# Transformer layer: windowed sink attention with latent keys, ternary feed-forward network

A Trainium2 kernel in raw Bass, and a series of changes to it. Each change is traced through the code, then its result is given.

The kernel runs one transformer layer over four batches as a software pipeline: `schedule` issues four `body` rounds on every engine plus the loop over the middle batches, and a round does the front half of batch `b + 1` beside the back half of batch `b`. PE does all products and transposes into three two-bank PSUM slots, `ring`, taken in rotation, and into the single banks `acc` and `aux`. ACT and DVE evacuate them as high and low halves, Pool does elementwise work in SBUF, and SP loads residuals and stores results. Each step of a batch increments a semaphore counted per batch, and `wait` and `wait_before` turn a batch number into a target. In the opening round (`front` without `back`) the ternary weights are also transposed through `acc` and `aux`; in the last round (`back` without `front`) the feed-forward product uses ring slots that the front half no longer needs.

## The inputs

The reference program's inputs, by name, type and shape:

~~~text
L0_attn_x: float32 [4, 256, 256]
L0_attn_Wq: float32 [256, 256]
L0_attn_Wkv_down: float32 [64, 256]
L0_attn_Wk_up: float32 [256, 64]
L0_attn_Wv_up: float32 [256, 64]
L0_attn_Wo: float32 [256, 256]
L0_ffn_w_fc: float32 [1024, 256]
L0_ffn_w_proj: float32 [256, 1024]
~~~

## The kernel

This version passes the check below. Parts that the changes do not touch are left out, as marked.

~~~python
import concourse.bass as bass
from concourse import mybir
from contextlib import ExitStack
B, T, C, L, H, F = 4, 256, 256, 64, 16, 1024
HD = C // H
P = 128
WINDOW, SINK = 64, 4
TT_ = T // P
CC = C // P
FC = F // P
G = 4
NT = H // G
BLK = 64
VW = HD + 1
QB = 128.0
LN_EPS, FFN_EPS = 1e-5, 1e-6
BIAS_ROWS = BLK + 2 * H + SINK
MASKED = -(2.0 ** 100)
NORM = 2.0 ** 8
KV_SCALE = 2.0 ** -6
LEAST = 2.0 ** -32
def layer_kernel(nc, x, wq, wkv, wku, wvu, wo, wfc, wproj, c_idf, c_idh, c_idb, c_mask0, c_mask1,
# ... lines 23 to 25 left out
    ALU = mybir.AluOpType
    ACT = mybir.ActivationFunctionType
    AX = mybir.AxisListType
    ctx = ExitStack()
    with ctx:
        def sb(name, shape, dt):
            return ctx.enter_context(nc.sbuf_tensor(name, shape, dt))
        def sem(name):
            return ctx.enter_context(nc.semaphore(name))
# ... lines 35 to 103 left out
        Q = sb("Q", [P, NT, T], fp16)
        KH = sb("KH", [P, NT, T], fp16)
        KL = sb("KL", [P, NT, T], fp16)
        BDH = sb("BDH", [P, NT, P], fp16)
        BDL = sb("BDL", [P, NT, P], fp16)
        VH = sb("VH", [P, 3, H, VW], fp16)
        VL = sb("VL", [P, 3, H, VW], fp16)
        vs32 = sb("vs32", [H * SINK, H, HD], fp32)
        VSH = sb("VSH", [H * SINK, H, VW], fp16)
        VSL = sb("VSL", [H * SINK, H, VW], fp16)
# ... lines 114 to 118 left out
        EH = sb("EH", [P, G, NT, T], fp16)
        EL = sb("EL", [P, G, NT, T], fp16)
        ES32 = sb("ES32", [H * SINK, T], fp32)
        ESH = sb("ESH", [H * SINK, T], fp16)
        ESL = sb("ESL", [H * SINK, T], fp16)
# ... lines 124 to 145 left out
        ring = [ctx.enter_context(nc.psum_tensor(f"ring{i}", [P, 2, 512], fp32)) for i in range(3)]
        aux = ctx.enter_context(nc.psum_tensor("aux", [P, 512], fp32))
        acc = ctx.enter_context(nc.psum_tensor("acc", [P, 512], fp32))
        ps_wq, ps_wku, ps_wvu = ring[0][:, 0, :], ring[0][0:L, 1, 0:C], ring[0][0:L, 1, C:2 * C]
        ps_wkv, ps_wo = ring[1][:, 0, 0:CC * L], ring[1][:, 1, :]
        def stage(name, per):
            return sem(name), per, 0
        primed = []
        def primed_stage(name, per):
            primed.append(sem(name))
            return primed[-1], per, 1
# ... lines 157 to 159 left out
        N_SET = 8
        N_CONST = 16 * 11
# ... lines 162 to 183 left out
        DF, DB = 7, 10
        dve_f = stage("dve_f", DF); dve_b = stage("dve_b", DB)
        def wait(eng, st, b, k=None):
            s, per, start = st
            v = b * per + (per if k is None else k) + start
            if not isinstance(v, int) or v > start:
                eng.wait_ge(s, v)
        def wait_before(eng, st, b):
            wait(eng, st, b, 0)
        def wait_apart(eng, st, b, k=None):
            wait(eng, st, b, k)
            if not isinstance(b, int):
                eng.sem_inc(passed, 1)
        x_v = x.rearrange("b (i p) c -> b p i c", p=P)
        out_v = out.rearrange("b (i p) c -> b p i c", p=P)
        USES = (
# ... lines 200 to 207 left out
        NU = len(USES)
        assert NU % 3 == 0
        AT = {(n, i): u for u, (n, i, _) in enumerate(USES)}
        def take(eng, name, i, b, back, front):
            u = AT[(name, i)]
            v, cur = u, True
            while True:
# ... lines 215 to 227 left out
                for st, k in USES[v][2]:
                    if cur:
                        wait(eng, st, b + 1 if is_front else b, k)
                    elif is_front:
                        wait(eng, st, b, k)
# ... lines 233 to 235 left out
            return ring[u % 3]
        def hidden_slot(i, front):
            return ring[AT[("t2T", i)] % 3] if front else ring[AT[("p2", 1 + i)] % 3]
        def ffn_bank(front):
            return acc if front else ring[AT[("p2", 3)] % 3][:, 0, :]
        def schedule(eng, body):
            body(-2, False, False, True)
            body(-1, False, True, True)
            with eng.Fori(0, B - 2) as b:
                body(b, True, True, True)
            body(B - 2, True, True, False)
            body(B - 1, True, False, False)
        block = ctx.enter_context(nc.Block())
        @block.sync
        def _(sp):
# ... lines 251 to 256 left out
            for dst, src in ((rowlo, c_rowlo), (gmask, c_gmask), (vsmask, c_vsmask), (idh, c_idh), (VSH, c_vsones),
                             (idb, c_idb), (mask0, c_mask0), (mask1, c_mask1), (msink, c_msink), (mov, c_mov),
                             (bias, c_bias)):
                view = dst[:].bitcast(mybir.dt.uint16) if dst.dtype == bf16 else dst[:]
                sp.dma_start(view, src).then_inc(ld_const, 16)
            def body(b, back, front, rows):
                if back:
                    wait_before(sp, xa_ok, b)
                    sp.dma_start(xres[:], x_v[b]).then_inc(ld_res[0], 16)
                    wait(sp, o_ok, b)
                    sp.dma_start(out_v[b], ob[:]).then_inc(st_out[0], 16)
            schedule(sp, body)
            wait(sp, st_out, B - 1)
        @block.gpsimd
        def _(pool):
# ... lines 272 to 277 left out
            def norms():
                pool.wait_ge(bounds, 1)
                nc.gpsimd.tensor_tensor(rsq[:], sq[:], neghalf[:], ALU.pow).then_inc(pool_pro, 1)
                pool.wait_ge(pool_pro, 1)
                nc.gpsimd.tensor_tensor(root[:], sq[:], rsq[:], ALU.mult).then_inc(roots, 1)
            def low_half(b, r):
# ... lines 284 to 289 left out
                nc.gpsimd.tensor_tensor(EL[at].rearrange("p g t q -> p g (t q)"), E32[:, r],
                                        EH[at].rearrange("p g t q -> p g (t q)"), ALU.subtract).then_inc(el_ok[0], 1)
            def body(b, back, front, rows):
                f = b + 1
                n = b + 2
# ... lines 295 to 346 left out
                if back:
                    wait(pool, ffn_ok, b)
                    wait(pool, ld_res, b)
                    nc.gpsimd.tensor_tensor(xff[:], ffn[:], xres[:], ALU.add).then_inc(xa_ok[0], 1)
                if back and front:
                    wait(pool, xa_ok, b)
                    wait(pool, att_ok, b)
                    wait_before(pool, st_out, b)
                    nc.gpsimd.tensor_tensor(ob[:], att[:], xff[:], ALU.add).then_inc(o_ok[0], 1)
            schedule(pool, body)
        @block.scalar
        def _(act):
# ... lines 359 to 361 left out
            for n, w in enumerate((wq_r, wkv_r, wku_r, wvu_r, wo_r)):
# ... lines 363 to 366 left out
                flat = w[:].rearrange("p a k -> p (a k)") if len(w.shape) == 3 else w[:]
                nc.scalar.activation(junk[0:rows, n, 0:flat.shape[1]], flat, ACT.Square, accum_out=wsq[0:rows, n, 0:1]).then_inc(w_sq, 1)
            wait(act, xn_ok, 0)
            act.dma_start(xin[:], x_v[1]).then_inc(ld_x[0], 16)
            act.wait_ge(scales, 1)
            act.wait_ge(w_tr, 2)
            nc.scalar.activation(wkvT[:, 0], ps_wkv.rearrange("p (c l) -> p c l", c=CC), ACT.Copy, scale=sc[:, 1:2]).then_inc(w_ev, 1)
            for c in range(CC):
                nc.scalar.activation(wqT[:, 0, c, :, :, :], ps_wq[:, c * C:(c + 1) * C].rearrange("p (h e) -> p h e", h=H).unsqueeze(2).to_broadcast([P, H, 2, HD]),
                                     ACT.Copy, scale=sc[:, 0:1]).then_inc(w_ev, 1)
            act.wait_ge(w_tr, 3)
            nc.scalar.activation(woT[:, 0], ps_wo.rearrange("p (c k) -> p c k", c=CC), ACT.Copy, scale=sc[:, 4:5]).then_inc(w_ev, 1)
            def up_weights():
                nc.scalar.activation(wkT[:, 0], ps_wku.rearrange("p (h e) -> p h e", h=H).unsqueeze(2).to_broadcast([L, H, 2, HD]),
                                     ACT.Copy, scale=sc[0:L, 2:3]).then_inc(w_ev, 1)
                nc.scalar.activation(wvT[:, 0], ps_wvu, ACT.Copy, scale=sc[0:L, 3:4]).then_inc(w_ev, 1)
            def body(b, back, front, rows):
                f = b + 1
                def exponentials(r):
# ... lines 386 to 389 left out
                    if r == 0:
                        wait_before(act, el_ok, b)
                    nc.scalar.activation(E32[:, r], src[:], ACT.Exp, scale=un[:, 0:1]).then_inc(ex[0], 1)
                    nc.scalar.activation(EH[at].rearrange("p g t q -> p g (t q)"), src[:], ACT.Exp, scale=un[:, 0:1]).then_inc(exh[0], 1)
                if back and rows:
                    wait(act, xn_ok, b + 1)
# ... lines 396 to 404 left out
                if front:
                    wait(act, tr_x, f)
                    src = ring[AT[("f_tr", 0)] % 3]
                    if back:
                        wait(act, mm_q, b)
                    nc.scalar.activation(xhT[:], src[:, 0, :].rearrange("p (c t) -> p c t", c=CC), ACT.Copy).then_inc(xh_ok[0], 1)
                    if back:
                        wait(act, fc, b)
                    nc.scalar.activation(thT[:], src[:, 1, :].rearrange("p (c t) -> p c t", c=CC), ACT.Copy).then_inc(th_ok[0], 1)
                    if not back:
                        up_weights()
                if back:
                    wait(act, s2s, b)
                    wait_before(act, pv, b)
                    for e in (ES32, ESH):
                        nc.scalar.activation(e[:], aux[0:H * SINK, 0:T], ACT.Exp, scale=un[0:H * SINK, 0:1]).then_inc(exs[0], 1)
                    exponentials(0)
                    exponentials(1)
                if back:
                    exponentials(2)
                if front:
                    wait(act, mm_lat, f)
                    if back:
                        wait(act, mm_v, b)
                    nc.scalar.activation(latH[:], aux[0:L, 0:T], ACT.Copy).then_inc(lath_ok[0], 1)
                    nc.scalar.activation(latSH[:], aux[0:L, 0:SINK].unsqueeze(1).to_broadcast([L, H, SINK]),
                                         ACT.Copy).then_inc(lath_ok[0], 1)
# ... lines 432 to 435 left out
                if front:
                    wait(act, mm_q, f)
                    if back:
                        wait(act, q_ok, b)
                    nc.scalar.activation(qh[:], ring[AT[("f_q", 0)] % 3][:].rearrange("p a n -> p (a n)"), ACT.Copy).then_inc(qh_ok[0], 1)
                    wait(act, mm_k, f)
                    if back:
# ... lines 443 to 445 left out
                def hidden_high(i):
                    wait(act, tr_h, b, i + 1)
                    if i == 0:
                        wait_before(act, pr, b)
                    nc.scalar.activation(t2h[:, i].rearrange("p k n -> p (k n)"), hidden_slot(i, front)[:].rearrange("p a n -> p (a n)"),
                                         ACT.Copy).then_inc(t2h_ok[0], 1)
                if back:
                    hidden_high(0)
# ... lines 454 to 470 left out
                def transposed_high():
                    wait(act, tr_y, b)
                    wait_before(act, mm_wo, b)
                    nc.scalar.activation(yhT[:], aux[:].rearrange("p (c t) -> p c t", c=CC), ACT.Copy).then_inc(yh_ok[0], 1)
                def ffn_scaled(i):
                    wait(act, pr, b, i + 1)
                    wait(act, a2_ok, b, i + 1)
                    if i == 0:
                        wait_before(act, xa_ok, b)
                    nc.scalar.activation(ffn[:, i, :], ffn_bank(front)[:, i * C:(i + 1) * C], ACT.Copy, scale=a2[:, i:i + 1]).then_inc(ffn_ok[0], 1)
                if back and front:
                    transposed_high()
                    wait(act, pr, b)
                    ffn_scaled(0)
                    ffn_scaled(1)
                elif back:
                    wait(act, pr, b)
                    ffn_scaled(0)
                    ffn_scaled(1)
                    transposed_high()
                if back and rows:
                    n = b + 2
                    wait(act, gxq_ok, n)
                    wait(act, tr_x, f)
                    for i in range(TT_):
                        nc.scalar.activation(txs[:, i, :], cx[:, i, :], ACT.Copy, scale=gxq[:, i:i + 1]).then_inc(tx_ok[0], 1)
                if back and front:
                    wait(act, mm_wo, b)
                    wait_before(act, o_ok, b)
                    nc.scalar.activation(att[:], aux[:].rearrange("p (i c) -> p i c", i=TT_), ACT.Copy, scale=un[:, 1:2]).then_inc(att_ok[0], 1)
            def weights():
                act.wait_ge(ld_wf, 16)
                for c in range(FC):
                    nc.scalar.activation(tern[:, 0, c * C:(c + 1) * C], wfc_r[:, c, :], ACT.Abs,
                                         accum_out=wsum[:, 0, c:c + 1]).then_inc(w_abs, 1)
            def weights_transposed():
                for c, src in enumerate((acc[:], aux[:])):
                    act.wait_ge(w_tr, 4 + c)
                    nc.scalar.activation(fcT[:, c, :], src.bitcast(fp16), ACT.Copy).then_inc(w_ev, 1)
                for j, src in enumerate((acc[:], aux[:])):
                    act.wait_ge(w_tr, 6 + j)
                    nc.scalar.activation(prT[:, 4 * j:4 * j + 4, :], src.bitcast(fp16).rearrange("p (k c) -> p k c", k=4),
                                         ACT.Copy).then_inc(w_ev, 1)
            schedule(act, body)
        @block.vector
        def _(dve):
            def flat(t):
                return t.rearrange("p a n -> p (a n)")
            pro = [0]
            def did_pro(ins):
                pro[0] += 1
                ins.then_inc(dve_pro, 1)
            def settle_pro():
                dve.wait_ge(dve_pro, pro[0])
            def squared_norms():
                dve.wait_ge(w_sqtot, 1)
                nc.vector.tensor_scalar(sq[:], acc[:, 0:10].rearrange("p (a c) -> p a c", a=5)[:, :, 0], LEAST, None, ALU.max).then_inc(bounds, 1)
            def scale_factors():
                dve.wait_ge(roots, 1)
# ... lines 530 to 534 left out
            def weight_low_halves(up):
                def low(ev, k, lo, src, hi):
                    dve.wait_ge(w_ev, ev)
                    nc.vector.scalar_tensor_tensor(out=lo, in0=src, scalar=sc[0:src.shape[0], k:k + 1], in1=hi,
                                                   op0=ALU.mult, op1=ALU.subtract).then_inc(w_lo, 1)
# ... lines 540 to 549 left out
            def weights():
                dve.wait_ge(w_tot, 1)
                did_pro(nc.vector.tensor_reduce(out=gam[:], in_=acc[:, 0:2 * FC].rearrange("p (a c) -> p a c", a=2), axis=AX.X, op=ALU.add))
                settle_pro()
                nc.vector.tensor_scalar(gam128[:], gam[:], 1.0 / (F * C * QB), None, ALU.mult).then_inc(means, 1)
                did_pro(nc.vector.tensor_scalar(thr[:], gam[:], 1.0 / (F * C), FFN_EPS, ALU.mult, ALU.add))
                settle_pro()
                nc.vector.tensor_scalar(nthr[:], thr[:], -0.5, None, ALU.mult).then_inc(w_thr, 1)
                nc.vector.tensor_scalar(thr[:], thr[:], 0.5, None, ALU.mult).then_inc(w_thr, 1)
            def weight_sums():
                dve.wait_ge(ld_wp, 16)
                nc.vector.tensor_reduce(out=wsum[:, 1, :], in_=flat(wpr_r).rearrange("p (a k) -> p a k", k=C), axis=AX.X, op=ALU.add,
                                        apply_absolute_value=True).then_inc(w_abs, 1)
            def ternary(n):
                w = flat((wfc_r, wpr_r)[n])
                if n == 0:
                    did_pro(nc.vector.tensor_scalar(neg_t[:, n], w, nthr[:, n:n + 1], None, ALU.is_lt))
                    settle_pro()
                    dve.wait_ge(w_thr, 2)
                else:
                    dve.wait_ge(w_neg, 1)
                nc.vector.scalar_tensor_tensor(out=tern[:, n], in0=w, scalar=thr[:, n:n + 1], in1=neg_t[:, n],
                                               op0=ALU.is_gt, op1=ALU.subtract).then_inc(w_tern, 1)
            def body(b, back, front, rows):
                f = b + 1
                steps = {"f": 0, "b": 0}
                def did(ins, w):
                    steps[w] += 1
                    ins.then_inc((dve_f if w == "f" else dve_b)[0], 1)
                def settle(w, how=wait):
                    how(dve, dve_f if w == "f" else dve_b, b + 2 if w == "f" else b, steps[w])
                def maxima(r):
                    wait(dve, s1, f, r + 1)
                    src = ring[AT[("f_p1", r)] % 3]
                    if r < 2:
                        nc.vector.tensor_reduce(out=mx[:, 0, 8 * r:8 * r + 8], in_=src[:].rearrange("p a (t k) -> p (a t) k", t=NT),
                                                axis=AX.X, op=ALU.max).then_inc(red1[0], 1)
                    else:
                        gp, tp = divmod(r - 2, 2)
                        o = mx[:, 1, :].rearrange("p (g t) -> p g t", g=G)[:, 2 * gp:2 * gp + 2, 2 * tp:2 * tp + 2]
                        nc.vector.tensor_reduce(out=o, in_=src[:, :, 0:2 * (T - BLK)].rearrange("p a (t k) -> p a t k", t=2),
                                                axis=AX.X, op=ALU.max).then_inc(red1[0], 1)
# ... lines 592 to 599 left out
                def row_norm():
# ... lines 601 to 614 left out
                    nc.vector.tensor_scalar(nmx[:], mv2[:, :, 0], -1.0, None, ALU.mult).then_inc(nmx_ok[0], 1)
                def row_scale():
                    if back:
                        wait(dve, cx_ok, n)
                    else:
                        for i in range(TT_):
                            nc.vector.tensor_scalar(cx[:, i, :], xn[:, i, :], mv2[:, i, 0:1], None, ALU.subtract).then_inc(cx_ok[0], 1)
                        wait(dve, cx_ok, n)
                    if front:
                        wait(dve, pool_f, b + 1)
                    for i in range(TT_):
                        nc.vector.tensor_reduce(out=gx[:, i:i + 1], in_=cx[:, i, :], axis=AX.X, op=ALU.max,
                                                apply_absolute_value=True).then_inc(gx_ok[0], 1)
                    wait(dve, gx_ok, n)
                    did(nc.vector.reciprocal(gxr[:], gx[:]), "f")
                    settle("f")
                    nc.vector.tensor_scalar(gxq[:], gxr[:], QB, None, ALU.mult).then_inc(gxq_ok[0], 1)
                    if not back:
                        wait(dve, gxq_ok, n)
                        for i in range(TT_):
                            nc.vector.tensor_scalar(txs[:, i, :], cx[:, i, :], gxq[:, i:i + 1], None, ALU.mult).then_inc(tx_ok[0], 1)
                if back:
                    wait(dve, mT, b)
                    wait_before(dve, s2s, b)
                    nc.vector.tensor_copy(mov[BLK:BLK + 2 * H, :], aux[BLK:BLK + 2 * H, 0:T // 2].bitcast(bf16)).then_inc(mT_ok[0], 1)
                if not (back or front):
                    row_stats()
# ... lines 642 to 646 left out
                def hidden_centred(i):
                    wait(dve, gelu, b, i + 1)
                    for j in range(2):
                        did(nc.vector.bn_stats(sth[:, i, j, :], gl[:, i, 512 * j:512 * j + 512]), "b")
                    settle("b", wait_apart)
                    did(nc.vector.bn_aggr(mvh[:, i, :], flat(sth[:, i])), "b")
                    settle("b")
                    nc.vector.tensor_scalar(ch[:, i, :], gl[:, i, :], mvh[:, i, 0:1], None, ALU.subtract).then_inc(ch_ok[0], 1)
                def hidden_scaled(i):
                    wait(dve, ch_ok, b, i + 1)
                    if i == 0:
                        wait_before(dve, a2_ok, b)
                    nc.vector.tensor_reduce(out=gh[:, i:i + 1], in_=ch[:, i, :], axis=AX.X, op=ALU.max,
                                            apply_absolute_value=True).then_inc(gh_ok[0], 1)
                    wait(dve, gh_ok, b, i + 1)
                    did(nc.vector.reciprocal(ghr[:, i:i + 1], gh[:, i:i + 1]), "b")
                    settle("b")
                    nc.vector.tensor_scalar(t2s[:, i, :], ch[:, i, :], ghr[:, i:i + 1], QB, ALU.mult, ALU.mult).then_inc(t2[0], 1)
                def hidden_low(i):
                    wait(dve, t2h_ok, b, i + 1)
                    nc.vector.tensor_tensor(t2l[:, i].rearrange("p k n -> p (k n)"), hidden_slot(i, front)[:].rearrange("p a n -> p (a n)"),
                                            t2h[:, i].rearrange("p k n -> p (k n)"), ALU.subtract).then_inc(t2l_ok[0], 1)
                if back:
                    hidden_centred(0)
                if front:
                    wait(dve, tr_x, f)
                    src = ring[AT[("f_tr", 0)] % 3]
                    wait(dve, xh_ok, f)
                    nc.vector.tensor_tensor(xlT[:], src[:, 0, :].rearrange("p (c t) -> p c t", c=CC), xhT[:], ALU.subtract).then_inc(xl_ok[0], 1)
                    wait(dve, th_ok, f)
                    nc.vector.tensor_tensor(tlT[:], src[:, 1, :].rearrange("p (c t) -> p c t", c=CC), thT[:], ALU.subtract).then_inc(tl_ok[0], 1)
                if front and not back:
                    weight_low_halves(up=True)
                if back:
                    hidden_scaled(0)
                if rows and (front or back):
                    row_stats()
                if front and not back:
# ... lines 685 to 689 left out
                if front:
                    wait(dve, mm_lat, f)
                    wait(dve, lath_ok, f)
                    nc.vector.tensor_tensor(latL[:], aux[0:L, 0:T], latH[:], ALU.subtract).then_inc(latl_ok[0], 1)
                    nc.vector.tensor_tensor(latSL[:], aux[0:L, 0:SINK].unsqueeze(1).to_broadcast([L, H, SINK]), latSH[:], ALU.subtract).then_inc(latl_ok[0], 1)
                if rows and (front or back):
                    row_norm()
                if front and not back:
                    weights()
                if front:
# ... lines 700 to 703 left out
                    nc.vector.scalar_tensor_tensor(out=flat(Q), in0=qh[:], scalar=rowlo[:, 0:1],
                                                   in1=ring[AT[("f_q", 0)] % 3][:].rearrange("p a n -> p (a n)"),
                                                   op0=ALU.mult, op1=ALU.add).then_inc(q_ok[0], 1)
                    wait(dve, kh_ok, f)
                    nc.vector.scalar_tensor_tensor(out=flat(KL), in0=ring[AT[("f_k", 0)] % 3][:].rearrange("p a n -> p (a n)"), scalar=KV_SCALE,
                                                   in1=flat(KH), op0=ALU.mult, op1=ALU.subtract).then_inc(kl_ok[0], 1)
                    wait(dve, kl_ok, f)
                    for d, s in ((BDH, KH), (BDL, KL)):
                        o = flat(d).rearrange("p (t n) -> p t n", t=NT)
                        o = bass.AP(o.tensor, o.offset, [o.ap[0], [P + SINK, NT], [NT * SINK, G], [1, SINK]])
                        nc.vector.tensor_tensor(o, s[:, :, 0:SINK].unsqueeze(2).to_broadcast([P, NT, G, SINK]),
                                                gmask[:].unsqueeze(1).unsqueeze(3).to_broadcast([P, NT, G, SINK]), ALU.mult).then_inc(bd_ok[0], 1)
                    if not back:
                        ternary(0)
                if back:
                    hidden_low(0)
                if back and not front:
                    hidden_low(1)
                if back:
                    for i in range(TT_):
                        wait(dve, pv, b, i + 1)
                        o = (acc if i == 0 else aux)[:, 0:H * VW].rearrange("p (h d) -> p h d", h=H)
                        did(nc.vector.reciprocal(rden[:, i, :], o[:, :, HD]), "b")
                        settle("b")
                        if i == 0:
                            wait_before(dve, tr_y, b)
                        nc.vector.tensor_tensor(y[:, i, :].rearrange("p (h d) -> p h d", h=H), o[:, :, 0:HD],
                                                rden[:, i, :].unsqueeze(2).to_broadcast([P, H, HD]), ALU.mult).then_inc(y_ok[0], 1)
                if back and front:
                    hidden_low(1)
                if front:
                    wait(dve, vh_ok, f)
                    nc.vector.scalar_tensor_tensor(out=VL[:, :, :, 0:HD], in0=ring[AT[("f_v", 0)] % 3][:].rearrange("p a n -> p (a n)")[:, 0:3 * C]
                                                   .rearrange("p (j h d) -> p j h d", j=3, h=H), scalar=KV_SCALE, in1=VH[:, :, :, 0:HD],
                                                   op0=ALU.mult, op1=ALU.subtract).then_inc(v_ok[0], 1)
                    wait(dve, mm_v, f)
                    nc.vector.scalar_tensor_tensor(out=vs32[:], in0=ring[AT[("f_v", 0)] % 3][0:H * SINK, 1, C:2 * C].rearrange("p (h d) -> p h d", h=H), scalar=KV_SCALE,
                                                   in1=vsmask[:].unsqueeze(2).to_broadcast([H * SINK, H, HD]), op0=ALU.mult, op1=ALU.mult).then_inc(vs_ok[0], 1)
                if back:
                    wait(dve, yh_ok, b)
                    wait_before(dve, mm_wo, b)
                    nc.vector.tensor_tensor(ylT[:], aux[:].rearrange("p (c t) -> p c t", c=CC), yhT[:], ALU.subtract).then_inc(yl_ok[0], 1)
                if rows and back:
                    row_scale()
                if front:
                    for r in range(3):
                        maxima(r)
                    if not back:
                        ternary(1)
                if front:
                    for r in range(3, 6):
                        if rows and not back and r == 5:
                            row_scale()
                        maxima(r)
                    nc.vector.tensor_reduce(out=flat(smx), in_=ring[AT[("f_p1", 5)] % 3][:, 0, 512 - TT_ * H * SINK:512].rearrange("p (h s) -> p h s", s=SINK),
                                            axis=AX.X, op=ALU.max).then_inc(red1s[0], 1)
                    wait(dve, red1, f)
                    wait(dve, red1s, f)
                    nc.vector.tensor_tensor(flat(mm), flat(mx), flat(smx), ALU.max).then_inc(mm_ok[0], 1)
                    wait(dve, mm_ok, f)
                    if back:
                        wait(dve, mT, b)
                    nc.vector.tensor_scalar(mhl[:, :, 0, :], mm[:], -1.0, None, ALU.mult).then_inc(m_ok[0], 1)
                    wait(dve, m_ok, f, 1)
                    nc.vector.scalar_tensor_tensor(out=mhl[:, :, 1, :], in0=mm[:], scalar=-1.0, in1=mhl[:, :, 0, :],
                                                   op0=ALU.mult, op1=ALU.subtract).then_inc(m_ok[0], 1)
                if back and not front:
                    wait(dve, mm_wo, b)
                    wait(dve, xa_ok, b)
                    wait_before(dve, st_out, b)
                    nc.vector.scalar_tensor_tensor(out=ob[:], in0=aux[:].rearrange("p (i c) -> p i c", i=TT_), scalar=un[:, 1:2],
                                                   in1=xff[:], op0=ALU.mult, op1=ALU.add).then_inc(o_ok[0], 1)
                assert not rows or steps["f"] == DF, steps
                assert not back or steps["b"] == DB, steps
            schedule(dve, body)
        @block.tensor
        def _(pe):
            def flat(t):
                return t.rearrange("p a n -> p (a n)")
            pe.wait_ge(ld_id, 16)
            pe.wait_ge(ld_w[0], 16)
            for c in range(CC):
# ... lines 786 to 801 left out
            pe.wait_ge(w_sq, 5)
            nc.tensor.matmul(acc[:, 0:10], ones[:], flat(wsq), start=True, stop=True).then_inc(w_sqtot, 1)
            N_EV, N_LO = 6, 9
            HALVES = ((0, 0), (0, 1), (1, 0))
            def weight_totals():
                pe.wait_ge(w_abs, FC + 1)
                pe.wait_ge(bounds, 1)
                nc.tensor.matmul(acc[:, 0:2 * FC], ones[:], flat(wsum), start=True, stop=True).then_inc(w_tot, 1)
            def first_ternary():
                pe.wait_ge(w_tern, 1)
                pe.wait_ge(means, 1)
                wait(pe, latl_ok, 0)
                for c, dst in enumerate((acc[:], aux[:])):
                    for k in range(FC):
                        last = nc.tensor.transpose(dst.bitcast(fp16)[:, k * P:(k + 1) * P],
                                                   tern[:, 0, k * C + c * P:k * C + (c + 1) * P], idh[:])
                    last.then_inc(w_tr, 1)
            def second_ternary():
                pe.wait_ge(w_tern, 2)
                for j, dst in enumerate((acc[:], aux[:])):
                    pe.wait_ge(w_ev, N_EV + 1 + j)
                    for k in range(4):
                        for c in range(CC):
                            last = nc.tensor.transpose(dst.bitcast(fp16)[:, k * C + c * P:k * C + (c + 1) * P],
                                                       tern[:, 1, c * F + (4 * j + k) * P:c * F + (4 * j + k + 1) * P], idh[:])
                    last.then_inc(w_tr, 1)
            def body(b, back, front, rows):
                f = b + 1
                def slot(name, i=0):
                    return take(pe, name, i, b, back, front)
                def fc_tile(i):
                    if i == 0:
                        wait(pe, th_ok, b); wait(pe, tl_ok, b)
                    s = slot("fc", i)
                    for n in range(2):
                        for m, (c, src) in enumerate([(c, src) for src in (thT, tlT) for c in range(CC)]):
                            last = nc.tensor.matmul(s[:, n, :], src[:, c, i * P:(i + 1) * P], fcT[:, c, 512 * n:512 * n + 512],
                                                    start=(m == 0), stop=(m == 2 * CC - 1))
                    last.then_inc(fc[0], 1)
# ... lines 841 to 848 left out
                def window_scores(r):
                    if r == 0:
                        if not back:
                            pe.wait_ge(ld_const, N_CONST)
                        wait(pe, q_ok, f)
                        wait(pe, kh_ok, f)
                    s = slot("f_p1", r)
                    q0, k0, heads, mask = (0, 0, range(NT), mask0) if r < 2 else (P, BLK, range(2 * (r % 2), 2 * (r % 2) + 2), mask1)
                    n, gp = mask.shape[1], (r if r < 2 else (r - 2) // 2)
                    for a in range(2):
                        nc.tensor.matmul(s[:, a, 0:n * len(heads)].rearrange("p (t k) -> p t k", t=len(heads)), idb[:],
                                         mask[:].unsqueeze(1).to_broadcast([P, len(heads), n]), start=True, stop=False, skip_group_check=True)
                    for j, t in enumerate(heads):
                        for a in range(2):
                            g = 32 * (2 * gp + a)
                            last = nc.tensor.matmul(s[:, a, n * j:n * j + n], Q[g:g + 32, t, q0:q0 + P], KH[g:g + 32, t, k0:k0 + n],
                                                    start=False, stop=True, skip_group_check=True)
                    if r == 5:
                        last = sink_scores(s[:, 0, 512 - TT_ * H * SINK:512])
                    last.then_inc(s1[0], 1)
# ... lines 869 to 945 left out
                def k_products():
# ... lines 947 to 956 left out
                    last.then_inc(mm_k[0], 1)
                def hidden_transposed(i):
                    wait(pe, t2, b, i + 1)
                    if front:
                        slot("t2T", i)
                    else:
                        wait(pe, exh, b, 2 + i)
                    s = hidden_slot(i, front)
                    for k in range(FC):
                        last = nc.tensor.transpose(s[:, k // 4, (k % 4) * P:(k % 4 + 1) * P], t2s[:, i, k * P:(k + 1) * P], idf[:])
                    last.then_inc(tr_h[0], 1)
                def second_product(i):
                    wait(pe, t2h_ok, b, i + 1)
                    wait(pe, t2l_ok, b, i + 1)
                    o = ffn_bank(front)
                    if not front:
                        wait(pe, exh, b)
                    for k in range(FC):
                        for src in (t2h, t2l):
                            last = nc.tensor.matmul(o[:, i * C:(i + 1) * C], src[:, i, k, :], prT[:, k, :],
                                                    start=(k == 0 and src is t2h), stop=(k == FC - 1 and src is t2l), skip_group_check=True)
                    last.then_inc(pr[0], 1)
                def values(probs, probs_sink, parts_v, first):
                    for i, o in ((0, acc), (1, aux)):
                        for n, (_, vsink) in enumerate(parts_v):
                            nc.tensor.matmul(o[:, 0:H * VW], probs_sink[:, i * P:(i + 1) * P], vsink[:].rearrange("p h d -> p (h d)"),
                                             start=(first and n == 0), stop=False, skip_group_check=True)
                        for h in range(H):
                            t, g = divmod(h, G)
                            parts = ((0, P, 0, 0),) if i == 0 else ((0, BLK, P, 1), (BLK, BLK, P + BLK, 2))
                            for p0, m, q0, v in parts:
                                for w, _ in parts_v:
                                    last = nc.tensor.matmul(o[p0:p0 + m, h * VW:(h + 1) * VW], probs[:, g, t, q0:q0 + m], w[:, v, h, :],
                                                            start=False, stop=not first, skip_group_check=True)
                        if not first:
                            last.then_inc(pv[0], 1)
                if front:
                    q_products()
                    k_products()
                    if not back:
                        weight_totals()
                if back:
                    hidden_transposed(0)
                    if not front:
                        hidden_transposed(1)
                    wait(pe, vs_ok, b)
                    wait(pe, exs, b)
                    wait(pe, exh, b)
                    wait_before(pe, ffn_ok, b)
                    if front:
                        wait(pe, latl_ok, f)
                    values(EH, ESH, ((VH, VSH), (VL, VSL)), True)
                    if front:
                        hidden_transposed(1)
                    else:
                        second_product(0)
                        second_product(1)
                    wait(pe, els, b)
                    wait(pe, el_ok, b)
                    values(EL, ESL, ((VH, VSH),), False)
                if front:
                    s = slot("f_v")
                    for j in range(3):
                        for n, (l_half, w_half) in enumerate(HALVES):
                            last = nc.tensor.matmul(s[:, j // 2, (j % 2) * C:(j % 2 + 1) * C], (latH, latL)[l_half][:, BLK * j:BLK * j + P],
                                                    wvT[:, w_half], start=(n == 0), stop=(n == 2), skip_group_check=True)
                    for n, (l_half, w_half) in enumerate(HALVES):
                        last = nc.tensor.matmul(s[0:H * SINK, 1, C:2 * C], (latSH, latSL)[l_half][:].rearrange("p h s -> p (h s)"), wvT[:, w_half],
                                                start=(n == 0), stop=(n == 2), skip_group_check=True)
                    last.then_inc(mm_v[0], 1)
                if back:
                    wait(pe, y_ok, b)
                    for c in range(CC):
                        for i in range(TT_):
                            last = nc.tensor.transpose(aux[:, c * T + i * P:c * T + (i + 1) * P], y[:, i, c * P:(c + 1) * P], idf[:])
                    last.then_inc(tr_y[0], 1)
                for i in range(TT_):
                    if back and front:
                        second_product(i)
                    if i == 1 and back:
                        wait(pe, yh_ok, b)
                        wait(pe, yl_ok, b)
                        for j in range(TT_):
                            for n, (y_half, w_half) in enumerate(HALVES):
                                for c in range(CC):
                                    last = nc.tensor.matmul(aux[:, j * C:(j + 1) * C], (yhT, ylT)[y_half][:, c, j * P:(j + 1) * P], woT[:, w_half, c, :],
                                                            start=(n == 0 and c == 0), stop=(n == 2 and c == CC - 1), skip_group_check=True)
                        last.then_inc(mm_wo[0], 1)
                    if front:
                        for r in range(3 * i, 3 * i + 3):
                            window_scores(r)
                            if not back and r == 2:
                                first_ternary()
                            if not back and r == 4:
                                second_ternary()
                if front and not back:
                    pe.wait_ge(w_ev, N_EV + 4)
            schedule(pe, body)
def shape_constants():
    import numpy as np
    def bf16_bits(a):
        return (np.ascontiguousarray(a, np.float32).view(np.uint32) >> 16).astype(np.uint16)
    k = {}
    k["c_idf"] = np.eye(P, dtype=np.float32)
    k["c_idh"] = np.eye(P, dtype=np.float16)
    k["c_idb"] = bf16_bits(np.eye(P))
    q, j = np.arange(T)[:, None], np.arange(T)[None, :]
    band = (j <= q) & (j >= q - (WINDOW - 1))
    mask = np.where(band, 0.0, MASKED)
    k["c_mask0"] = bf16_bits(mask[0:P, 0:P])
    k["c_mask1"] = bf16_bits(mask[P:T, BLK:T])
    sink = np.where(np.arange(SINK)[None, :] <= q - WINDOW, 0.0, MASKED)
    k["c_msink"] = bf16_bits(np.tile(sink[0:P], (1, H)))
    bias = np.zeros((BIAS_ROWS, 2 * H + 1, P), np.float32)
    for hm in range(H):
        bias[0:BLK, hm] = mask[0:BLK, 0:P]
        bias[0:BLK, H + hm] = mask[BLK:P, 0:P]
        for n in (hm, H + hm):
            bias[BLK + hm, n] = bias[BLK + H + hm, n] = 1.0
        bias[BLK + hm, 2 * H, hm * SINK:(hm + 1) * SINK] = 1.0
        bias[BLK + H + hm, 2 * H, hm * SINK:(hm + 1) * SINK] = 1.0
        for s in range(SINK):
            bias[BLK + 2 * H + s, 2 * H, hm * SINK + s] = MASKED
    k["c_bias"] = bf16_bits(bias)
    mov = np.zeros((BIAS_ROWS, T), np.float32)
    mov[0:BLK] = np.tile(np.eye(BLK), (1, T // BLK))
    mov[BLK + 2 * H:] = (sink != 0).T
    k["c_mov"] = bf16_bits(mov)
    p = np.arange(P)
    k["c_rowlo"] = -((p % 32) >= HD).astype(np.float32)[:, None]
    k["c_gmask"] = (p[:, None] // 32 == np.arange(G)[None, :]).astype(np.float32)
    hm = np.arange(H * SINK) // SINK
    own = ((hm % NT) * G + hm // NT)[:, None] == np.arange(H)[None, :]
    k["c_vsmask"] = own.astype(np.float32)
    k["c_vsones"] = np.zeros((H * SINK, H, VW), np.float16)
    k["c_vsones"][:, :, HD] = own
    return k
_INS = ["L0_attn_x", "L0_attn_Wq", "L0_attn_Wkv_down", "L0_attn_Wk_up", "L0_attn_Wv_up", "L0_attn_Wo",
        "L0_ffn_w_fc", "L0_ffn_w_proj"]
def kernel(**inputs):
# ... lines 1097 to 1102 left out
    for name, a in {**given, **shape_constants()}.items():
        arrays[f"in_{name}"] = a
        args.append(nc.dram_tensor(f"in_{name}", a.shape, mybir.dt.from_np(a.dtype), kind="ExternalInput").ap())
    args.append(nc.dram_tensor("out_0", (B, T, C), mybir.dt.float32, kind="ExternalOutput").ap())
# ... lines 1107 to 1110 left out
~~~

## The check

Each version is built for the chip and then run in the instruction-level simulator with its race detector on. The run must end, and the outputs must be finite and agree with the reference within bounds. A version can fail by a data race (a PSUM bank conflict among them), a semaphore race, a deadlock, NaN or inf, wrong values, a read of memory that it has not written, or a refusal by the build. The simulator fills memory that was never written with NaN and refuses most reads of bytes that still belong to an earlier tile.

## Change 1, to the kernel above

~~~diff
--- before.py
+++ after.py
@@ -484,7 +484,6 @@
                     ffn_scaled(0)
                     ffn_scaled(1)
                 elif back:
-                    wait(act, pr, b)
                     ffn_scaled(0)
                     ffn_scaled(1)
                     transposed_high()
@@ -752,8 +751,6 @@
                         ternary(1)
                 if front:
                     for r in range(3, 6):
-                        if rows and not back and r == 5:
-                            row_scale()
                         maxima(r)
                     nc.vector.tensor_reduce(out=flat(smx), in_=ring[AT[("f_p1", 5)] % 3][:, 0, 512 - TT_ * H * SINK:512].rearrange("p (h s) -> p h s", s=SINK),
                                             axis=AX.X, op=ALU.max).then_inc(red1s[0], 1)
@@ -773,6 +770,8 @@
                     wait_before(dve, st_out, b)
                     nc.vector.scalar_tensor_tensor(out=ob[:], in0=aux[:].rearrange("p (i c) -> p i c", i=TT_), scalar=un[:, 1:2],
                                                    in1=xff[:], op0=ALU.mult, op1=ALU.add).then_inc(o_ok[0], 1)
+                if rows and front and not back:
+                    row_scale()
                 assert not rows or steps["f"] == DF, steps
                 assert not back or steps["b"] == DB, steps
             schedule(dve, body)
@@ -825,6 +824,7 @@
                             last = nc.tensor.transpose(dst.bitcast(fp16)[:, k * C + c * P:k * C + (c + 1) * P],
                                                        tern[:, 1, c * F + (4 * j + k) * P:c * F + (4 * j + k + 1) * P], idh[:])
                     last.then_inc(w_tr, 1)
+                pe.wait_ge(w_ev, N_EV + 4)
             def body(b, back, front, rows):
                 f = b + 1
                 def slot(name, i=0):
@@ -1045,12 +1045,10 @@
                     if front:
                         for r in range(3 * i, 3 * i + 3):
                             window_scores(r)
-                            if not back and r == 2:
-                                first_ternary()
-                            if not back and r == 4:
-                                second_ternary()
+                    if front and not back and i == 0:
+                        first_ternary()
                 if front and not back:
-                    pe.wait_ge(w_ev, N_EV + 4)
+                    second_ternary()
             schedule(pe, body)
 def shape_constants():
     import numpy as np
~~~

The change drops ACT's full `pr` wait before `ffn_scaled` in the last round, moves the opening round's `row_scale` to the end of the DVE body, and runs `second_ternary`, now with the `w_ev` wait, after every `window_scores`. Two things are to be checked: whether ACT reads `ffn_bank` only while PE is not writing that bank, and whether the reordered `w_tern`, `w_tr` and `w_ev` waits can all be met.

In the last round `ffn_bank` is `ring[AT[("p2", 3)] % 3][:, 0, :]`, 512 fp32 columns, which is one 2 KiB bank. PE fills columns 0 to 255 in `second_product(0)` and columns 256 to 511 in `second_product(1)` directly after it, with one `pr` increment each. ACT now enters `ffn_scaled(0)` with `wait(act, pr, b, i + 1)`, which asks for the first of the two. Its other waits, `a2_ok` and the earlier batches' `xa_ok`, concern `a2` and the reuse of `ffn`, not these matmuls.

ACT can therefore read columns 0 to 255 while PE writes columns 256 to 511. The Trainium skill's page "PSUM — Partial Sum Buffer" says that two engines on one bank and quadrant collide even at disjoint columns, and that nothing arbitrates.

The weight waits can be met. `first_ternary` raises `w_tr` from 3 to 5, the `fcT` copies raise `w_ev` from 6 to 8, `second_ternary` raises `w_tr` to 7, and the `prT` copies bring `w_ev` to 10. The shared bank remains unordered.

Verdict: it fails with a data race.

Result: the version failed with a data race.

~~~text
PsumBankConflict: PSUM bank conflict (core 0): Activation READ(ring0) and the earlier PE WRITE(ring0) both use PSUM bank 0, partitions 0-31, and nothing orders them: the earlier instruction is PE instruction #1918 and engine Activation is only synchronized with PE instructions through #1902. Two engines may not access one 2048-byte PSUM bank within the same 32-partition quadrant at the same time, reads included and whether or not their bytes overlap (here partitions 0-127 on PE and 0-127 on Activation): the bank is one single-ported RAM per partition and the hardware does not arbitrate. On trn2 the NEFF runs to completion and NRT reports TRAINIUM_NC_ERROR_TYPE_PSUM_COLLISION (NRT_EXEC_COMPLETED_WITH_ERR, code 1004), a colliding read can return corrupted data and a colliding Activation or DVE write is mostly dropped; measured for every pairing of a PE write, an Activation read or write and a DVE read or write in one block, clean across quadrants and across banks. Order the two with a semaphore wait, or put them on different banks. (neuron-cc's scheduler fences such pairs, in a pass concourse does not run; Tile serializes the accesses to each PSUM bank.)
[cut]
~~~

## Change 2, to the kernel above

~~~diff
--- before.py
+++ after.py
@@ -997,8 +997,6 @@
                         weight_totals()
                 if back:
                     hidden_transposed(0)
-                    if not front:
-                        hidden_transposed(1)
                     wait(pe, vs_ok, b)
                     wait(pe, exs, b)
                     wait(pe, exh, b)
@@ -1006,11 +1004,7 @@
                     if front:
                         wait(pe, latl_ok, f)
                     values(EH, ESH, ((VH, VSH), (VL, VSL)), True)
-                    if front:
-                        hidden_transposed(1)
-                    else:
-                        second_product(0)
-                        second_product(1)
+                    hidden_transposed(1)
                     wait(pe, els, b)
                     wait(pe, el_ok, b)
                     values(EL, ESL, ((VH, VSH),), False)
~~~

The change gives the last round the same PE order as the others around the two `values` calls, with `hidden_transposed(1)` between them and no `second_product` calls there. Two things are to be checked: whether `hidden_transposed(1)` is issued before anything PE waits on depends on its `tr_h`, and whether `pr` still reaches the count that `ffn_scaled` waits for in the last round.

Ahead of `hidden_transposed(1)` PE now waits for `vs_ok`, `exs`, `exh` and `wait_before(pe, ffn_ok, b)`. `vs_ok` of batch 3 comes from the previous round's front half, `exs` and `exh` count exponentials, and the `ffn_ok` wait asks only for batches 0 to 2. The call still precedes `els`, `el_ok` and the second `values`, so `hidden_low(1)`, ahead of DVE's `pv` loop, is served. This place holds.

Beyond its starting count, `pr` is incremented only in `second_product`, twice per batch. The tail calls it under `if back and front:`, which is False for batch 3, and the removed branch held the only other calls. Batches 0 to 2 add six beyond the starting count; `wait(act, pr, b)` for batch 3 needs eight.

ACT parks there, in front of `transposed_high()`, so `yh_ok` misses its fourth increment. PE stops at `wait(pe, yh_ok, b)`, DVE stops on the same semaphore before `ylT`, Pool waits for `ffn_ok` and SP for `o_ok`. PE has no `pr` increment left to issue, so ACT's wait is never met.

Verdict: it deadlocks.

Result: the version deadlocked.

~~~text
DeadlockException: Deadlock detected!
simulate(): machine quiescent with 5 timeline(s) still parked — deadlock:
  The program has branches, so an instruction said to be still to come may never run.
  Core 0: ACT is stuck at I-634 (EventSemaphore, just before kernel.py:480): pr (Sem188) is 7 and must be >= 9. Everything found on this core that adds to it has run; PE I-2417 (Matmult, kernel.py:976) is the last in program order.
  Core 0: DVE is stuck at I-1121 (EventSemaphore, just before kernel.py:745): yh_ok (Sem177) is 3 and must be >= 4. ACT I-642 (Activation, kernel.py:474) would add 1, but comes 6 instructions after I-634, where ACT is stuck.
[cut]
~~~

## Change 3, to the kernel above

~~~diff
--- before.py
+++ after.py
@@ -1024,6 +1024,8 @@
                         last = nc.tensor.matmul(s[0:H * SINK, 1, C:2 * C], (latSH, latSL)[l_half][:].rearrange("p h s -> p (h s)"), wvT[:, w_half],
                                                 start=(n == 0), stop=(n == 2), skip_group_check=True)
                     last.then_inc(mm_v[0], 1)
+                if front and not back:
+                    first_ternary()
                 if back:
                     wait(pe, y_ok, b)
                     for c in range(CC):
@@ -1031,8 +1033,14 @@
                             last = nc.tensor.transpose(aux[:, c * T + i * P:c * T + (i + 1) * P], y[:, i, c * P:(c + 1) * P], idf[:])
                     last.then_inc(tr_y[0], 1)
                 for i in range(TT_):
-                    if back and front:
-                        second_product(i)
+                    if back:
+                        wait(pe, t2h_ok, b, i + 1)
+                        wait(pe, t2l_ok, b, i + 1)
+                        for k in range(FC):
+                            for src in (t2h, t2l):
+                                last = nc.tensor.matmul(acc[:, i * C:(i + 1) * C], src[:, i, k, :], prT[:, k, :],
+                                                        start=(k == 0 and src is t2h), stop=(k == FC - 1 and src is t2l), skip_group_check=True)
+                        last.then_inc(pr[0], 1)
                     if i == 1 and back:
                         wait(pe, yh_ok, b)
                         wait(pe, yl_ok, b)
@@ -1045,12 +1053,8 @@
                     if front:
                         for r in range(3 * i, 3 * i + 3):
                             window_scores(r)
-                            if not back and r == 2:
-                                first_ternary()
-                            if not back and r == 4:
-                                second_ternary()
                 if front and not back:
-                    pe.wait_ge(w_ev, N_EV + 4)
+                    second_ternary()
             schedule(pe, body)
 def shape_constants():
     import numpy as np
~~~

The change moves `first_ternary` ahead of the window scores and `second_ternary` behind them, removes the closing `w_ev` wait, and adds an inline second product into `acc` for every back round. Two things are to be checked: whether `acc` and `aux` are rewritten only after ACT has copied them into `prT`, and whether `pr` and `ffn_bank` give `ffn_scaled` finished sums in the last round.

`second_ternary` transposes into `acc` and then `aux`, raising `w_tr` to 6 and 7. Its own waits ask for `w_ev` 7 and 8, the two `fcT` copies. ACT then reads `acc` and `aux` into `prT` and reports `w_ev` 9 and 10. With `pe.wait_ge(w_ev, N_EV + 4)` removed, no printed PE line waits for those counts, and `second_ternary` is now the end of PE's opening round.

The next round opens `aux` with the transposed maxima, which DVE copies from `aux[BLK:BLK + 2 * H, 0:T // 2]` after `mT`. Their source `mhl` is finished by DVE behind `s1`, `red1` and `mm_ok`, none of which follows ACT's `prT` copy. PE can write partitions 64 to 95 of `aux` while ACT still reads all 128 partitions of that bank.

The second place holds. In the last round `second_product(0)` and `second_product(1)` still fill `ffn_bank` and supply the two `pr` increments awaited; the inline pair comes later and writes only `acc`. The reuse of `aux` is what has no order.

Verdict: it fails with a data race.

Result: the version failed with a data race.

~~~text
PsumBankConflict: PSUM bank conflict (core 0): PE WRITE(aux) and the earlier Activation READ(aux) both use PSUM bank 6, partitions 64-95, and nothing orders them: the earlier instruction is Activation instruction #34 and engine PE is only synchronized with Activation instructions through #32. Two engines may not access one 2048-byte PSUM bank within the same 32-partition quadrant at the same time, reads included and whether or not their bytes overlap (here partitions 0-127 on Activation and 64-95 on PE): the bank is one single-ported RAM per partition and the hardware does not arbitrate. On trn2 the NEFF runs to completion and NRT reports TRAINIUM_NC_ERROR_TYPE_PSUM_COLLISION (NRT_EXEC_COMPLETED_WITH_ERR, code 1004), a colliding read can return corrupted data and a colliding Activation or DVE write is mostly dropped; measured for every pairing of a PE write, an Activation read or write and a DVE read or write in one block, clean across quadrants and across banks. Order the two with a semaphore wait, or put them on different banks. (neuron-cc's scheduler fences such pairs, in a pass concourse does not run; Tile serializes the accesses to each PSUM bank.)
[cut]
~~~

## Change 4, to the kernel above

~~~diff
--- before.py
+++ after.py
@@ -752,8 +752,6 @@
                         ternary(1)
                 if front:
                     for r in range(3, 6):
-                        if rows and not back and r == 5:
-                            row_scale()
                         maxima(r)
                     nc.vector.tensor_reduce(out=flat(smx), in_=ring[AT[("f_p1", 5)] % 3][:, 0, 512 - TT_ * H * SINK:512].rearrange("p (h s) -> p h s", s=SINK),
                                             axis=AX.X, op=ALU.max).then_inc(red1s[0], 1)
@@ -773,6 +771,8 @@
                     wait_before(dve, st_out, b)
                     nc.vector.scalar_tensor_tensor(out=ob[:], in0=aux[:].rearrange("p (i c) -> p i c", i=TT_), scalar=un[:, 1:2],
                                                    in1=xff[:], op0=ALU.mult, op1=ALU.add).then_inc(o_ok[0], 1)
+                if rows and front and not back:
+                    row_scale()
                 assert not rows or steps["f"] == DF, steps
                 assert not back or steps["b"] == DB, steps
             schedule(dve, body)
@@ -825,6 +825,7 @@
                             last = nc.tensor.transpose(dst.bitcast(fp16)[:, k * C + c * P:k * C + (c + 1) * P],
                                                        tern[:, 1, c * F + (4 * j + k) * P:c * F + (4 * j + k + 1) * P], idh[:])
                     last.then_inc(w_tr, 1)
+                pe.wait_ge(w_ev, N_EV + 4)
             def body(b, back, front, rows):
                 f = b + 1
                 def slot(name, i=0):
@@ -1024,6 +1025,8 @@
                         last = nc.tensor.matmul(s[0:H * SINK, 1, C:2 * C], (latSH, latSL)[l_half][:].rearrange("p h s -> p (h s)"), wvT[:, w_half],
                                                 start=(n == 0), stop=(n == 2), skip_group_check=True)
                     last.then_inc(mm_v[0], 1)
+                if front and not back:
+                    first_ternary()
                 if back:
                     wait(pe, y_ok, b)
                     for c in range(CC):
@@ -1031,8 +1034,14 @@
                             last = nc.tensor.transpose(aux[:, c * T + i * P:c * T + (i + 1) * P], y[:, i, c * P:(c + 1) * P], idf[:])
                     last.then_inc(tr_y[0], 1)
                 for i in range(TT_):
-                    if back and front:
-                        second_product(i)
+                    if back:
+                        wait(pe, t2h_ok, b, i + 1)
+                        wait(pe, t2l_ok, b, i + 1)
+                        for k in range(FC):
+                            for src in (t2h, t2l):
+                                last = nc.tensor.matmul(acc[:, i * C:(i + 1) * C], src[:, i, k, :], prT[:, k, :],
+                                                        start=(k == 0 and src is t2h), stop=(k == FC - 1 and src is t2l), skip_group_check=True)
+                        last.then_inc(pr[0], 1)
                     if i == 1 and back:
                         wait(pe, yh_ok, b)
                         wait(pe, yl_ok, b)
@@ -1045,12 +1054,8 @@
                     if front:
                         for r in range(3 * i, 3 * i + 3):
                             window_scores(r)
-                            if not back and r == 2:
-                                first_ternary()
-                            if not back and r == 4:
-                                second_ternary()
                 if front and not back:
-                    pe.wait_ge(w_ev, N_EV + 4)
+                    second_ternary()
             schedule(pe, body)
 def shape_constants():
     import numpy as np
~~~

The change moves the opening round's `row_scale`, `first_ternary` and `second_ternary`, puts the `w_ev` wait inside `second_ternary`, and adds an inline second product into `acc` for every back round. Two things are to be checked: whether the last round's `pr` increments and `ffn_bank` still give `ffn_scaled` finished sums, and whether the moved steps leave every `w_tern`, `w_tr` and `w_ev` wait satisfiable.

In the last round PE still runs `second_product(0)` and `second_product(1)` into the `("p2", 3)` slot, which is `ffn_bank(False)`. Their two `pr` increments are what `wait(act, pr, b)` asks for, and the Trainium skill's page "TensorE: Matmul & The Clock Gate" says matmuls complete in program order, so both sums are finished. The inline pair follows, adds two more, and writes only `acc`, whose reading by DVE ended before `wait(pe, y_ok, b)` passed. With `front`, `ffn_bank` is `acc`, and the inline code has the operands, waits and two increments of `second_product`.

In the opening round the DVE steps ahead of `ternary(0)` use products PE issues before `first_ternary`. That raises `w_tr` from 3 to 5, and the `fcT` copies raise `w_ev` from 6 to 8. `ternary(1)` follows `maxima(2)`, and `window_scores` 3 to 5 never wait for it. `second_ternary` thus finds `w_tern` 2 and `w_ev` 7 and 8; it raises `w_tr` to 7, the `prT` copies bring `w_ev` to 10, and PE leaves with both banks read. `row_scale` still precedes the `DF` assertion.

Verdict: it passes the check.

Result: the version passed the check.
